# A change to a kernel

A Trainium2 kernel in Tile. Each change is traced through the code before it is run; then its result is given, and at the end why.

## The inputs

From the reference program:

~~~python
kernel_name = 'mk_gnn_resnorm_d2_gnn_r8_4a3870'
~~~

The reference program's inputs, by name, type and shape:

~~~text
x: float32 [12500, 64]
src: int32 [200000]
dst: int32 [200000]
edge_attr_32: float32 [200000, 32]
edge_type_8: int32 [200000]
L0_gnn_u: float32 [16, 32]
L0_gnn_W1: float32 [192, 64]
L0_gnn_b1: float32 [64]
L0_gnn_W2: float32 [160, 64]
L0_gnn_b2: float32 [64]
L1_gnn_fc_weight: float32 [8, 64, 64]
L1_gnn_attn_weight: float32 [8, 128, 1]
~~~

## The kernel

This version passes the check below.

~~~python
from contextlib import ExitStack
import concourse.bass as bass
import concourse.tile as tile
from concourse import mybir
from concourse._compat import with_exitstack
from concourse.bass import ds
from concourse.ap import dram_disjoint_views
from concourse.masks import make_identity
F32 = mybir.dt.float32
BF16 = mybir.dt.bfloat16
I32 = mybir.dt.int32
AF = mybir.ActivationFunctionType
OP = mybir.AluOpType
AX = mybir.AxisListType
ENG = mybir.EngineType
PSUM = bass.MemoryType.PSUM
N, E, D, DE, NR = 12500, 200000, 64, 32, 8
P = 125
EC = 128
NT = N // P
KS = 4
RE = KS * EC
S = 2
K = S * KS
RQ = 4
NCE = -(-E // EC)
NRE = -(-NCE // KS)
NRUN = -(-NRE // RQ) * RQ
NC = NRUN * KS
NG = -(-NRE // S)
W = 96
NWIN = (N + W - 1) // W
GX = 5
FIRST = 90
NSL = NG - FIRST
LAST = 6
NPT, JT, JQ = 5, 20, 4
NP = 128 * JT
MID = 3
NTAB = NPT * NP
NQ1 = 4
Q = 3 * NR + 1
C = D + 1
EPS = 1e-5
@with_exitstack
def gnn_kernel(ctx: ExitStack, tc, x, xT, xP, src, dstp, dst, et, eaT, u, W1, b1, W2, b2, fc, aw, out):
    nc = tc.nc
    consts = ctx.enter_context(tc.tile_pool(name="consts", bufs=1))
    keep = ctx.enter_context(tc.tile_pool(name="keep", bufs=1))
    dram = ctx.enter_context(tc.tile_pool(name="dram", bufs=1, space=bass.MemoryType.DRAM))
    fixed = ctx.enter_context(tc.tile_pool(name="fixed", bufs=1, space=PSUM))
    a_tab = dram.tile([NTAB, D], F32, name="a_tab")
    b_tab = dram.tile([NTAB, D], F32, name="b_tab")
    z_tab = dram.tile([N * NR, D + 1], F32, name="z_tab")
    d_tab = dram.tile([N + W, Q], BF16, name="d_tab")
    x1_tab = dram.tile([N, D], F32, name="x1_tab")
    bases = dram.tile([3, NRUN], F32, name="bases")
    rel_tab = dram.tile([NRUN, RE], BF16, name="rel_tab")
    views = {"z": z_tab, "d": d_tab, "x1": x1_tab, "out": out}
    views = {name: [*dram_disjoint_views(t[:, :], LAST), t[:, :]] for name, t in views.items()}
    def place(name, i=None):
        return views[name][max(-1, i - NG + LAST) if i is not None else -1]
    def gather(to, table, idx, chunks):
        for k in range(chunks):
            nc.gpsimd.indirect_dma_start(
                out=to[:, k, :], out_offset=None, in_=table[:, :],
                in_offset=bass.IndirectOffsetOnAxis(ap=idx[:, k:k + 1], axis=0))
        if chunks < to.shape[1]:
            nc.gpsimd.memset(to[:, chunks:, :], 0.0)
    nodes = ctx.enter_context(ExitStack())
    npool = nodes.enter_context(tc.tile_pool(name="nodes", bufs=1))
    xa = npool.tile([2 * D, NTAB], F32, name="xa")
    bpool = nodes.enter_context(tc.tile_pool(name="sources", bufs=12))
    def rows_of(table, idx, n, chunks):
        bg = bpool.tile([EC, n * KS, D], F32, name="bg")
        gather(bg, table, idx, chunks)
        return bg
    with (
        tc.tile_pool(name="pre", bufs=1) as pre,
        tc.tile_pool(name="pre_ps", bufs=1, space=PSUM) as pps,
        tc.manual_schedule(),
    ):
        NQ = NRUN // RQ
        part = [slice(k * NP, (k + 1) * NP) for k in range(NPT)]
        half = [slice(k * NP // 2, (k + 1) * NP // 2) for k in range(NPT)]
        src_h = keep.tile([EC, GX * K], I32, name="src_h")
        nc.sync.dma_start(src_h, src[:, :GX * K])
        w1x = consts.tile([2 * D, 2, D], F32, name="w1x")
        for h in range(2):
            nc.scalar.dma_start(w1x[h * D:(h + 1) * D], W1[0:2 * D, :].rearrange("(s i) o -> i s o", s=2))
        u0 = consts.tile([DE, 1], F32, name="u0")
        nc.scalar.dma_start(u0, u[0:1, :].rearrange("o c -> c o"))
        w1u = consts.tile([DE, D], F32, name="w1u")
        nc.scalar.dma_start(w1u, W1[2 * D + DE:, :])
        c1 = consts.tile([128, D], F32, name="c1")
        nc.scalar.dma_start(c1, b1.partition_broadcast(128))
        dg = pre.tile([NQ, RQ, RE], I32, name="dg")
        nc.sync.dma_start(dg, dst.rearrange("(q r) e -> q r e", r=RQ))
        for k in range(NPT):
            (nc.scalar if k == 0 or k % 2 else nc.sync).dma_start(xa[:, half[k]], xP[:, half[k]])
        w2u = consts.tile([DE, D], F32, name="w2u")
        nc.sync.dma_start(w2u, W2[2 * D:, :])
        c2 = consts.tile([P, D], F32, name="c2")
        nc.sync.dma_start(c2, b2.partition_broadcast(P))
        w1e = consts.tile([128, D], F32, name="w1e")
        nc.sync.dma_start(w1e[W:, :], W1[2 * D:2 * D + DE, :])
        dst_i = keep.tile([EC, NC], I32, name="dst_i")
        nc.sync.dma_start(dst_i, dstp)
        src_i = keep.tile([EC, NC], I32, name="src_i")
        nc.sync.dma_start(src_i, src)
        ident = consts.tile([128, 128], F32, name="ident")
        make_identity(nc, ident)
        none = consts.tile([128, 1], F32, name="none")
        nc.vector.memset(none, 0.0)
        iota = consts.tile([128, 128], F32, name="iota")
        nc.gpsimd.iota(iota, pattern=[[1, 128]], base=0, channel_multiplier=0,
                       allow_small_or_imprecise_dtypes=True)
        iota_p = consts.tile([128, 1], F32, name="iota_p")
        nc.gpsimd.iota(iota_p, pattern=[[0, 1]], base=0, channel_multiplier=1,
                       allow_small_or_imprecise_dtypes=True)
        steps = consts.tile([128, NWIN], F32, name="steps")
        nc.gpsimd.iota(steps, pattern=[[W, NWIN]], base=0, channel_multiplier=0,
                       allow_small_or_imprecise_dtypes=True)
        firsts = consts.tile([P, NT], F32, name="firsts")
        nc.gpsimd.iota(firsts, pattern=[[P, NT]], base=0, channel_multiplier=0,
                       allow_small_or_imprecise_dtypes=True)
        paces = consts.tile([1, NSL], F32, name="paces")
        nc.gpsimd.iota(paces, pattern=[[P, NSL]], base=0, channel_multiplier=0,
                       allow_small_or_imprecise_dtypes=True)
        own_rows = [rows_of(x, src_h[:, g * K:(g + 1) * K], S, K) for g in range(GX)]
        eps = consts.tile([P, 1], F32, name="eps")
        nc.vector.memset(eps, EPS)
        one_f = consts.tile([1, 1], F32, name="one_f")
        nc.vector.memset(one_f, 1.0)
        ones_row = consts.tile([1, W], BF16, name="ones_row")
        nc.vector.memset(ones_row, 1.0)
        dqs = []
        for j in range(2):
            t = keep.tile([P, Q], BF16, name=f"dq{j}")
            nc.vector.memset(t[:, 3 * NR:], 1.0)
            dqs.append(t)
        zero_q = pre.tile([W, Q], BF16, name="zero_q")
        nc.vector.memset(zero_q, 0.0)
        lo = [pre.tile([1, 2 * NG], F32, name=f"lo{i}") for i in range(2)]
        for t in lo:
            nc.vector.memset(t, float(N))
        up = [pre.tile([1, 2 * NSL], F32, name=f"up{i}") for i in range(2)]
        for t in up:
            nc.vector.memset(t, float(P))
        nc.sync.dma_start(d_tab[N:, :], zero_q)
        minus_p = consts.tile([128, 1], F32, name="minus_p")
        nc.vector.tensor_scalar_mul(minus_p, iota_p, -1.0)
        psc = fixed.tile([128, 512], F32, name="psc")
        nc.vector.tensor_copy(psc[:, :W], iota[:, :W])
        iota_n, iota_r = psc[:EC, :W], psc[:EC, :NR]
        def common(c, wu):
            n = c.shape[0]
            ps = pps.tile([128, D], F32, name="ps_c", tag="ps_ab0", bufs=3)
            nc.tensor.matmul(ps[:n], u0.to_broadcast([DE, n]), wu, start=True, stop=True)
            nc.vector.tensor_add(c, c, ps[:n])
        low = pre.tile([NQ, RQ], F32, name="low")
        nc.vector.tensor_reduce(low, dg, AX.X, OP.min)
        nc.sync.dma_start(bases[0].rearrange("(q r) -> q r", r=RQ), low)
        base_b = keep.tile([EC, NRUN], F32, name="base_b")
        nc.sync.dma_start(base_b, bases[0].partition_broadcast(EC))
        dr = pre.tile([NQ, RQ, RE], BF16, name="dr")
        nc.vector.tensor_sub(dr, dg, low.unsqueeze(2).to_broadcast([NQ, RQ, RE]))
        nc.sync.dma_start(rel_tab.rearrange("(q r) e -> q r e", r=RQ), dr)
        high = pre.tile([NQ, RQ], F32, name="high")
        nc.vector.tensor_reduce(high, dg, AX.X, OP.max)
        nc.vector.tensor_sub(high, high, low)
        past = pre.tile([NQ, RQ, NWIN], F32, name="past")
        nc.vector.tensor_tensor(past, steps[:NQ, None, :].to_broadcast([NQ, RQ, NWIN]),
                                high.unsqueeze(2).to_broadcast([NQ, RQ, NWIN]), OP.is_le)
        count = pre.tile([NQ, RQ], F32, name="count")
        nc.vector.tensor_reduce(count, past, AX.X, OP.add)
        nc.sync.dma_start(bases[1].rearrange("(q r) -> q r", r=RQ), count)
        begun = pre.tile([NQ, RQ, NT], F32, name="begun")
        nc.vector.tensor_tensor(begun, firsts[:NQ, None, :].to_broadcast([NQ, RQ, NT]),
                                low.unsqueeze(2).to_broadcast([NQ, RQ, NT]), OP.is_le)
        at = pre.tile([NQ, RQ], F32, name="at")
        nc.vector.tensor_reduce(at, begun, AX.X, OP.add)
        nc.vector.tensor_scalar(at, at, -1.0, float(P), OP.add, OP.mult)
        nc.sync.dma_start(bases[2].rearrange("(q r) -> q r", r=RQ), at)
        both = pre.tile([1, 3, NRUN], F32, name="both")
        nc.sync.dma_start(both, bases.rearrange("(o s) r -> o s r", o=1))
        common(c1, w1u)
        def tables(k):
            b_k = pre.tile([128, JT, D], F32, name="b_s", bufs=3)
            a_k = pre.tile([128, JT, D], F32, name="a_s", bufs=3)
            for i in range(0, JT // 2, JQ):
                n = min(JQ, JT // 2 - i)
                ps = [pps.tile([128, JQ, 2, D], F32, name=f"ps_ab{h}", bufs=3) for h in range(2)]
                for j in range(n):
                    at = k * NP // 2 + (i + j) * 128
                    for h in range(2):
                        rows = slice(h * D, (h + 1) * D)
                        nc.tensor.matmul(ps[h][:, j, :, :], xa[rows, at:at + 128], w1x[rows, :, :], start=True, stop=True)
                for h in range(2):
                    mine = slice(2 * i + h, 2 * (i + n), 2)
                    nc.scalar.copy(b_k[:, mine, :], ps[h][:, :n, 1, :])
                    nc.vector.tensor_add(a_k[:, mine, :], ps[h][:, :n, 0, :], c1[:, None, :].to_broadcast([128, n, D]))
            nc.scalar.dma_start(b_tab[part[k], :].rearrange("(p j) d -> p j d", j=JT), b_k)
            nc.sync.dma_start(a_tab[part[k], :].rearrange("(p j) d -> p j d", j=JT), a_k)
            nc.scalar.copy(xa[D:, half[k]], none[D:].to_broadcast([D, NP // 2]))
            nc.scalar.copy(xa[D:, half[NPT - 1].stop:][:, half[k]], none[D:].to_broadcast([D, NP // 2]))
        for k in range(MID):
            tables(k)
        aws = []
        for j in range(4):
            t = npool.tile([128, S, D], F32, name=f"aw{j}")
            nc.scalar.copy(t[W:, :, :], w1e[W:, None, :].to_broadcast([DE, S, D]))
            aws.append(t)
        et_i = keep.tile([EC, NC], I32, name="et_i")
        w2x = consts.tile([2 * D, D], F32, name="w2x")
        fcw = consts.tile([2 * D, NR, D], F32, name="fcw")
        wsd = consts.tile([D, 2, NR], F32, name="wsd")
        awb = consts.tile([D, 2, NR, D], F32, name="awb")
        loads = [(et_i, et), (w2x, W2[0:2 * D, :]), *((fcw[h * D:(h + 1) * D], fc.rearrange("r i o -> i r o")) for h in range(2))]
        loads += [(awb[:, s, :, :], aw[:, s * D:(s + 1) * D].partition_broadcast(D)) for s in range(2)]
        loads += [(xa[:D, p:p + 2500], xT[:, p:p + 2500]) for p in range(0, N, 2500)]
        rel = keep.tile([EC, NC], F32, name="rel")
        nc.vector.tensor_sub(
            rel.rearrange("p (r k) -> p r k", k=KS), dst_i.rearrange("p (r k) -> p r k", k=KS),
            base_b.unsqueeze(2).to_broadcast([EC, NRUN, KS]))
        row_i = keep.tile([EC, NC], I32, name="row_i")
        def later():
            nc.vector.scalar_tensor_tensor(row_i, src_i, float(NR), et_i, OP.mult, OP.add)
            for s in range(2):
                nc.vector.tensor_mul(awb[:, s, :, :], awb[:, s, :, :], fcw[:D])
                nc.vector.tensor_reduce(wsd[:, s, :], awb[:, s, :, :], AX.X, OP.add)
        base_row = keep.tile([1, NRUN], I32, name="base_row")
        count_row = keep.tile([1, NRUN], I32, name="count_row")
        rest = keep.tile([1, 1], I32, name="rest")
        slot_row = keep.tile([1, NSL], I32, name="slot_row")
        nc.vector.tensor_copy(base_row, both[:, 0, :])
        nc.vector.tensor_copy(count_row, both[:, 1, :])
        more = pre.tile([1, 1], F32, name="more")
        nc.vector.tensor_reduce(more, both[:, 1, :], AX.X, OP.max)
        one = pre.tile([1, 1], F32, name="one")
        nc.vector.tensor_scalar(one, more, 1.5, None, OP.is_lt)
        nc.vector.tensor_reduce(lo[0][:, :NG - 1], both[:, 2, S:].rearrange("o (g s) -> o g s", s=S), AX.X, OP.min)
        step = 1
        while step < NG:
            nc.vector.tensor_tensor(lo[1][:, :NG], lo[0][:, :NG], lo[0][:, step:step + NG], OP.min)
            lo.reverse()
            step *= 2
        nc.vector.scalar_tensor_tensor(up[0][:, NSL:], lo[0][:, FIRST:NG], one, paces, OP.mult, OP.subtract)
        step = 1
        while step < NSL:
            nc.vector.tensor_tensor(up[1][:, NSL:], up[0][:, NSL:], up[0][:, NSL - step:2 * NSL - step], OP.min)
            up.reverse()
            step *= 2
        done = pre.tile([1, NSL], F32, name="done")
        nc.vector.scalar_tensor_tensor(done, up[0][:, NSL:], float(P), paces, OP.min, OP.add)
        nc.vector.tensor_scalar(rest, done[:, NSL - 1:], float(N), None, OP.is_lt)
        nc.vector.tensor_scalar(slot_row, done, -float(P), 0.0, OP.add, OP.max)
        for k in range(MID, NPT):
            tables(k)
        common(c2, w2u)
    def window_of(row, at, *engines):
        return nc.values_load(row[0:1, at], engines=engines, min_val=0, max_val=N - 1,
                              skip_runtime_bounds_check_because="a destination, so a node")
    def values(row, engine, most):
        return list(nc.values_load_multi_w_load_instructions(
            row, engines=[engine], min_val=0, max_val=most,
            skip_runtime_bounds_check_because="each is of a node")[1])
    def any_left():
        return nc.values_load(rest[0:1, 0:1], min_val=0, max_val=1)
    def anew(edges, node):
        with tc.For_i(0, NRUN) as r:
            n = nc.values_load(count_row[0:1, ds(r, 1)], min_val=1, max_val=NWIN)
            with tc.For_i(0, n) as w:
                edges(r, w)
        with tc.For_i(0, N, P) as n0:
            node(nc.s_assert_within(n0, 0, N - P, skip_runtime_bounds_check_because="the first node of a tile"))
    def spread(psum, row, n):
        if row.shape[0] == W:
            return row
        ps = psum.tile([W, n, 512], F32, name="ps_row")
        for s in range(n):
            nc.tensor.matmul(ps[:, s, :RE], ones_row, row[:, s, :], start=True, stop=True)
        return ps[:, :, :RE]
    def choose(work, rel_of, n, bufs=2):
        oh = work.tile([EC, n * KS, W], F32, name="oh", bufs=bufs)
        nc.vector.tensor_tensor(oh, iota_n[:, None, :].to_broadcast([EC, n * KS, W]),
                                rel_of.unsqueeze(2).to_broadcast([EC, n * KS, W]), OP.is_equal)
        return oh
    def further(work, r, w):
        chunks = ds(r * KS, KS)
        idx = work.tile([EC, KS], I32, name="x_idx")
        nc.vector.tensor_copy(idx, src_i[:, chunks])
        rl = work.tile([EC, KS], F32, name="x_rel")
        nc.vector.tensor_scalar(rl, dst_i[:, chunks], base_b[:, ds(r, 1)], None, OP.subtract)
        nc.vector.tensor_scalar(rl, rl, steps[:, ds(w, 1)], None, OP.subtract)
        row_i = work.tile([1, RE], I32, name="x_row_i")
        nc.sync.dma_start(row_i, dst[ds(r, 1), :])
        nc.vector.tensor_scalar(row_i, row_i, base_b[0:1, ds(r, 1)], None, OP.subtract)
        row = work.tile([1, 1, RE], BF16, name="x_row")
        nc.vector.tensor_scalar(row[:, 0, :], row_i, steps[0:1, ds(w, 1)], None, OP.subtract)
        base = nc.s_assert_within(
            window_of(base_row, ds(r, 1), ENG.DVE, ENG.SP, ENG.Activation) + w * W, 0, N - 1,
            skip_runtime_bounds_check_because="the window holds a destination of the run")
        return idx, rl, row, base
    def sum0(work, psum, n, raw, bg_of, rel_of, row_of, ea_of, wins_of, aw_t, xa=xa):
        row = row_of()
        cb = work.tile([128, n, RE], F32, name="cb", bufs=4)
        nc.sync.dma_start(cb[W:, :, :], ea_of.rearrange("r c e -> c r e"))
        for s, b in enumerate(wins_of(ENG.SP)):
            nc.sync.dma_start(aw_t[:W, s, :], a_tab[ds(b, W), :])
        bg = bg_of()
        yield
        ps_row = spread(psum, row, n)
        if raw:
            bT = work.tile([D, n, RE], F32, name="bT", bufs=3)
            turned = psum.tile([D, n, KS, EC], F32, name="turned")
            for s in range(n):
                for i in range(KS):
                    nc.tensor.transpose(turned[:, s, i, :], bg[:, s * KS + i, :], ident)
                nc.scalar.copy(bT[:, s, :], turned[:, s, :, :].rearrange("d i e -> d (i e)"))
        yield
        nc.vector.tensor_scalar(cb[:W, :, :], ps_row, iota_p[:W], None, OP.is_equal)
        yield
        pm = psum.tile([EC, n * KS, D], F32, name="pm")
        for k in range(n * KS):
            s, i = divmod(k, KS)
            nc.tensor.matmul(pm[:, k, :], cb[:, s, i * EC:(i + 1) * EC], aw_t[:, s, :], start=True, stop=not raw)
            if raw:
                nc.tensor.matmul(pm[:, k, :], bT[:, s, i * EC:(i + 1) * EC], w1x[:D, 1, :], start=False, stop=True)
        oh = choose(work, rel_of, n)
        yield
        msg = work.tile([EC, n * KS, D], F32, name="msg")
        if raw:
            nc.scalar.activation(msg, pm, AF.Relu)
        else:
            nc.vector.tensor_add(msg, pm, bg)
            nc.scalar.activation(msg, msg, AF.Relu)
        yield
        pa = psum.tile([128, n, W], F32, name="pa")
        for k in range(n * KS):
            s, i = divmod(k, KS)
            nc.tensor.matmul(pa[D:, s, :], msg[:, k, :], oh[:, k, :], start=(i == 0), stop=(i == KS - 1))
        yield
        wins = wins_of(ENG.DVE)
        yield
        for s, b in enumerate(wins):
            mine = xa[D:, ds(b, W)]
            nc.vector.tensor_add(mine, mine, pa[D:, s, :])
    def parts(work, v, to, shape):
        rest = work.tile(shape, F32, name="rest")
        nc.vector.tensor_copy(to(0), v)
        nc.vector.tensor_sub(rest, v, to(0))
        nc.vector.tensor_copy(to(1), rest)
        nc.vector.tensor_sub(to(2), rest, to(1))
    def finish0(work, psum, n0_of, dq, xa=xa, i=None, bank="pz"):
        at = n0_of(ENG.SP)
        xn = work.tile([P, D], F32, name="xn", bufs=6)
        nc.sync.dma_start(xn, x[ds(at, P), :])
        yield
        n0 = n0_of(ENG.DVE)
        yield
        xs = work.tile([2 * D, P], F32, name="xs")
        nc.vector.tensor_copy(xs, xa[:, ds(n0, P)])
        yield
        po = psum.tile([P, D], F32, name="po")
        nc.tensor.matmul(po, xs, w2x, start=True, stop=True)
        yield
        y = work.tile([P, D], F32, name="y")
        nc.vector.tensor_add(y, po, c2)
        nc.vector.scalar_tensor_tensor(y, y, 0.0, xn, OP.max, OP.add)
        st = work.tile([P, nc.vector.BN_STATS_DIM], F32, name="ln_st")
        nc.vector.bn_stats(out=st, in_=y)
        mv = work.tile([P, nc.vector.BN_AGGR_DIM], F32, name="ln_mv")
        nc.vector.bn_aggr(out=mv, in_=st)
        v = work.tile([P, 1], F32, name="ln_v1")
        nc.scalar.activation(v, mv[:, 1:2], AF.Sqrt, bias=eps)
        yield
        nc.vector.reciprocal(v, v)
        x1 = work.tile([P, 2, D], F32, name="x1")
        nc.vector.tensor_scalar(x1, y[:, None, :].to_broadcast([P, 2, D]), mv[:, 0:1], v, OP.subtract, OP.mult)
        nc.sync.dma_start(place("x1", i)[ds(at, P), :], x1[:, 0, :])
        yield
        pz = psum.tile([128, 2, 512], F32, name=bank)
        px = pz[:, 1, 256:256 + P]
        nc.tensor.transpose(px, x1.rearrange("p h d -> p (h d)"), ident[:P, :P])
        yield
        x1T = work.tile([2 * D, P], F32, name="x1T")
        nc.vector.tensor_copy(x1T, px)
        yield
        for h in range(2):
            rows = slice(h * D, (h + 1) * D)
            nc.tensor.matmul(pz[:P, h, :256], x1T[rows], fcw[rows, h * NR // 2:(h + 1) * NR // 2, :], start=True, stop=True)
        yield
        pw = psum.tile([P, D], F32, name="pw")
        nc.tensor.matmul(pw[:, :2 * NR], x1T[:D], wsd.rearrange("d s r -> d (s r)"), start=True, stop=True)
        yield
        z = work.tile([P, NR, D + 1], F32, name="z", bufs=3)
        nc.scalar.copy(z[:, :, :D].rearrange("p (h r) d -> p h r d", h=2),
                       pz[:P, :, :256].rearrange("p h (r d) -> p h r d", d=D))
        nc.vector.tensor_copy(z[:, :, D], pw[:, :NR])
        nc.sync.dma_start(
            place("z", i)[ds(at * NR, P * NR), :].rearrange("(p r) c -> p (r c)", r=NR),
            z.rearrange("p r c -> p (r c)"))
        parts(work, pw[:, NR:2 * NR], lambda i: dq[:, i * NR:(i + 1) * NR], [P, NR])
        nc.sync.dma_start(place("d", i)[ds(at, P), :], dq)
    def slot(i):
        return lambda engine: nc.values_load(
            slot_row[0:1, i - FIRST:i - FIRST + 1], engines=[engine], min_val=0, max_val=N - P,
            skip_runtime_bounds_check_because="the first node of a tile")
    def span(g):
        n = min(S, NRE - g * S)
        return n, min(n * KS, NCE - g * K), slice(g * K, g * K + n * KS)
    def row_load(work, g):
        def load():
            n = span(g)[0]
            row = work.tile([W, n, RE], BF16, name="row", bufs=4)
            nc.sync.dma_start(row.rearrange("p s e -> p (s e)"),
                              rel_tab[g * S:g * S + n, :].rearrange("s e -> (s e)").partition_broadcast(W))
            return row
        return load
    def wins_load(g):
        return lambda engine: values(base_row[0:1, g * S:g * S + span(g)[0]], engine, N - 1)
    def all_of(pieces):
        for _ in pieces:
            pass
    class Banks:
        def __init__(self, pool, tags={}, **bufs):
            self.pool, self.tags, self.bufs = pool, tags, bufs
        def tile(self, shape, dt, name):
            return self.pool.tile(shape, dt, name=name, tag=self.tags.get(name, name), bufs=self.bufs.get(name, 1))
    groups, slots = {}, {}
    def group(g):
        if 0 <= g < NG:
            next(groups[g], None)
    def node(i):
        if i in slots:
            next(slots[i], None)
    def in_order(pieces):
        for piece in pieces.split():
            {"g": group, "n": node, "s": scaled}[piece[0]](NG + int(piece[1:]))
    def scaled(i):
        next(scales[i], None)
    with (
        tc.tile_pool(name="l0", bufs=2) as work,
        tc.tile_pool(name="l0_ps", bufs=1, space=PSUM) as pool,
        tc.manual_schedule(),
    ):
        psum = Banks(pool, {"po": "small", "pw": "small", "turned": "pz"})
        for i in range(-3, NG - 2):
            g = i + 3
            if g < NG:
                n, chunks, c = span(g)
                bg_of = (lambda g=g: own_rows[g]) if g < GX else (
                    lambda c=c, n=n, chunks=chunks: rows_of(b_tab, src_i[:, c], n, chunks))
                groups[g] = sum0(work, psum, n, g < GX, bg_of, rel[:, c], row_load(work, g),
                                 eaT[g * S:g * S + n], wins_load(g), aws[g % 4])
            if FIRST <= g < NG:
                slots[g] = finish0(work, psum, slot(g), dqs[g % 2], i=g, bank="ps_row" if g == NG - 1 else "pz")
            group(i + 3)
            if i >= 2 and loads:
                nc.scalar.dma_start(*loads.pop(0))
            if i == 20:
                later()
            node(i + 3)
            node(i - 2)
            group(i)
            node(i - 1)
            node(i - 2)
            group(i)
            group(i + 2)
            group(i)
            node(i)
            node(i - 1)
            node(i - 2)
            node(i - 1)
            group(i)
            node(i)
            node(i - 1)
            group(i + 3)
            group(i + 1)
            node(i)
        in_order("""
            n-4 n-3 n-3 g-2 g-1 g-2 g-2 n-4 g-1 g-2 n-1 n-2 n-2 n-4 g-1 g-1 g-1 n-2 n-1 n-3
            n-2 n-3 n-1 n-3 n-1 n-3 n-2 n-1 n-3 n-2 n-2 n-1 n-1 n-2 n-2 n-2 n-1 n-1 n-1""")
    nodes.close()
    def sums_of(pool):
        acc = pool.tile([C, N + W], F32, name="acc")
        top = pool.tile([C, N + W], F32, name="top")
        for t in (acc, top):
            nc.scalar.copy(t, none[:C].to_broadcast([C, N + W]))
        return acc, top
    sums = ctx.enter_context(ExitStack())
    acc, top = sums_of(sums.enter_context(tc.tile_pool(name="late", bufs=1)))
    def sum1(work, psum, n, chunks, idx, rel_of, et_of, row_of, wins_of, odd=0):
        row = row_of()
        dw = work.tile([W, n, Q], BF16, name="dw", bufs=4)
        for s, b in enumerate(wins_of(ENG.SP)):
            nc.sync.dma_start(dw[:, s, :], d_tab[ds(b, W), :])
        zg = work.tile([EC, n * KS, C], F32, name="zg", bufs=5)
        gather(zg, z_tab, idx, chunks)
        yield
        off = work.tile([W, n, RE], BF16, name="off")
        nc.scalar.activation(off, spread(psum, row, n), AF.Abs, bias=minus_p[:W])
        yield
        yield
        ohT = work.tile([W, n, RE], BF16, name="ohT", bufs=4)
        nc.scalar.activation(ohT, off, AF.Relu, bias=1.0, scale=-1.0)
        yield
        pq = psum.tile([EC, n * KS, Q], F32, name="pq")
        for k in range(n * KS):
            s, i = divmod(k, KS)
            nc.tensor.matmul(pq[:, k, :], ohT[:, s, i * EC:(i + 1) * EC], dw[:, s, :], start=True, stop=True)
        yield
        oh = choose(work, rel_of, n, bufs=3)
        yield
        er = work.tile([EC, n * KS, NR], F32, name="er")
        nc.vector.tensor_tensor(er, iota_r[:, None, :].to_broadcast([EC, n * KS, NR]),
                                et_of.unsqueeze(2).to_broadcast([EC, n * KS, NR]), OP.is_equal)
        ed = work.tile([EC, n * KS, 3, NR], F32, name="ed")
        nc.vector.tensor_tensor(ed, pq[:, :, :3 * NR].rearrange("p k (j r) -> p k j r", j=3),
                                er.unsqueeze(2).to_broadcast([EC, n * KS, 3, NR]), OP.mult)
        e = work.tile([EC, n * KS], F32, name="e")
        nc.vector.tensor_reduce(e, ed.rearrange("p k j r -> p k (j r)"), AX.X, OP.add)
        yield
        nc.vector.tensor_add(e, e, zg[:, :, D])
        score = psc[:EC, W + odd * K:W + odd * K + n * KS]
        nc.vector.scalar_tensor_tensor(score, e, 0.0, pq[:, :, 3 * NR], OP.max, OP.mult)
        half = KS // 2
        by_run, es = oh.rearrange("p (s i) w -> p s i w", s=n), score.rearrange("p (s i) -> p s i", s=n)
        oe = work.tile([EC, n, half, W], F32, name="oe")
        other = psc[:EC, 128:128 + n * half * W].rearrange("p (s i w) -> p s i w", s=n, i=half)
        for to, i in ((oe, slice(0, half)), (other, slice(half, KS))):
            nc.vector.tensor_mul(to, by_run[:, :, i, :], es[:, :, i].unsqueeze(3).to_broadcast([EC, n, half, W]))
        t = work.tile([EC, n, W], F32, name="t")
        nc.vector.tensor_max(other[:, :, 1, :], oe[:, :, 1, :], other[:, :, 1, :])
        nc.vector.tensor_max(t, oe[:, :, 0, :], other[:, :, 0, :])
        nc.vector.tensor_max(t, t, other[:, :, 1, :])
        yield
        pt = psum.tile([128, n * (EC + W)], F32, name="pt")
        tt = pt[:W, :n * EC].rearrange("p (s e) -> p s e", s=n)
        rows = pt[:C, n * EC:].rearrange("p (s w) -> p s w", s=n)
        for s in range(n):
            nc.tensor.transpose(tt[:, s, :], t[:, s, :], ident[:EC, :EC])
        yield
        wins, wins_a = wins_of(ENG.DVE), wins_of(ENG.Activation)
        yield
        m = work.tile([W, n], F32, name="m")
        nc.vector.tensor_reduce(m, tt, AX.X, OP.max)
        for s in range(n):
            nc.tensor.matmul(rows[:, s, :], m[:, s:s + 1].to_broadcast([W, C]), ident[:W, :W],
                             start=True, stop=True)
        yield
        most = work.tile([C, n, W], F32, name="most")
        d = work.tile([C, n, W], F32, name="d")
        for s in range(S):
            if s < n:
                nc.vector.tensor_max(most[:, s, :], top[:, ds(wins[s], W)], rows[:, s, :])
                nc.vector.tensor_sub(d[:, s, :], top[:, ds(wins[s], W)], most[:, s, :])
                nc.scalar.copy(top[:, ds(wins_a[s], W)], most[:, s, :])
            yield
        pb = psum.tile([128, 2 * n * W + n + 3 * n * KS], F32, name="pb")
        factor, sums = (pb[:C, j * n * W:(j + 1) * n * W].rearrange("c (s w) -> c s w", s=n) for j in range(2))
        column = pb[:W, 2 * n * W:2 * n * W + n]
        pm = pb[:, 2 * n * W + n:].rearrange("p (k j) -> p k j", j=3)
        for s in range(n):
            nc.tensor.matmul(column[:, s:s + 1], most[0:1, s, :], one_f, start=True, stop=True)
        yield
        mq = work.tile([W, n, 3], BF16, name="mq")
        parts(work, column, lambda i: mq[:, :, i], [W, n])
        yield
        for k in range(n * KS):
            s, i = divmod(k, KS)
            nc.tensor.matmul(pm[:, k, :], ohT[:, s, i * EC:(i + 1) * EC], mq[:, s, :], start=True, stop=True)
        yield
        em = work.tile([EC, n * KS], F32, name="em")
        nc.vector.tensor_reduce(em, pm, AX.X, OP.add)
        nc.vector.tensor_sub(em, score, em)
        nc.scalar.activation(factor, d, AF.Exp)
        wz = work.tile([EC, n * KS, C], F32, name="wz")
        nc.scalar.activation(wz[:, :, D], em, AF.Exp)
        for k in range(n * KS):
            nc.scalar.activation(wz[:, k, :D], zg[:, k, :D], AF.Copy, scale=wz[:, k, D:])
        yield
        for k in range(n * KS):
            s, i = divmod(k, KS)
            nc.tensor.matmul(sums[:, s, :], wz[:, k, :], oh[:, k, :], start=(i == 0), stop=(i == KS - 1))
        yield
        for s, b in enumerate(wins):
            mine = acc[:, ds(b, W)]
            nc.vector.tensor_mul(mine, mine, factor[:, s, :])
            nc.vector.tensor_add(mine, mine, sums[:, s, :])
    def finish1(work, psum, n0_of, y_of, tell=lambda n0: None):
        n0 = n0_of(ENG.SP)
        xn = work.tile([P, D], F32, name="xn1", bufs=5)
        nc.sync.dma_start(xn, x1_tab[ds(n0, P), :])
        tell(n0)
        yield
        n0 = n0_of(ENG.Activation)
        own = work.tile([C, P], F32, name="own")
        nc.scalar.copy(own, acc[:, ds(n0, P)])
        yield
        pl = psum.tile([P, C], F32, name="pl")
        nc.tensor.transpose(pl, own, ident[:C, :C])
        yield
        y, mv = y_of()
        den = work.tile([P, 1], F32, name="den")
        nc.vector.tensor_scalar_max(den, pl[:, D:], 1e-30)
        nc.vector.reciprocal(den, den)
        nc.vector.scalar_tensor_tensor(y, pl[:, :D], den, xn, OP.mult, OP.add)
        st = work.tile([P, nc.vector.BN_STATS_DIM], F32, name="ln_st")
        nc.vector.bn_stats(out=st, in_=y)
        nc.vector.bn_aggr(out=mv, in_=st)
    def scale1(work, n0s, y, mv, js=(None,), last=False):
        n = len(n0s)
        v = work.tile([P, n], F32, name="ln_v")
        nc.scalar.activation(v, mv[:, :n, 1], AF.Sqrt, bias=eps)
        if not last:
            back = work.tile([1, 1], F32, name="back")
            nc.scalar.activation(back, none[:1], AF.Exp)
        yield
        nc.vector.reciprocal(v, v)
        shift = work.tile([P, n], F32, name="ln_shift")
        nc.vector.scalar_tensor_tensor(shift, mv[:, :n, 0], -1.0, v, OP.mult, OP.mult)
        yield
        for j, (n0, i) in enumerate(zip(n0s, js)):
            nc.scalar.activation(y[:, j, :], y[:, j, :], AF.Identity, bias=shift[:, j:j + 1], scale=v[:, j:j + 1])
            nc.sync.dma_start(place("out", i)[ds(n0, P), :], y[:, j, :])
    with (
        tc.tile_pool(name="l1", bufs=2) as work,
        tc.tile_pool(name="l1_ps", bufs=1, space=PSUM) as pool,
        tc.manual_schedule(),
    ):
        psum = Banks(pool, pq=2, pb=2)
        groups, slots, ys, scales, places = {}, {}, {}, {}, {}
        def y_of(i):
            q, at = divmod(i - FIRST, NQ1)
            if at == 0:
                ys[q] = (work.tile([P, NQ1, D], F32, name="y1"),
                         work.tile([P, NQ1, nc.vector.BN_AGGR_DIM], F32, name="ln_mv"))
            return ys[q][0][:, at, :], ys[q][1][:, at, :]
        for i in range(-3, NG - 2):
            g = i + 3
            if g < NG:
                n, chunks, c = span(g)
                groups[g] = sum1(work, psum, n, chunks, row_i[:, c], rel[:, c], et_i[:, c],
                                 row_load(work, g), wins_load(g), g % 2)
            if i >= FIRST:
                slots[i] = finish1(work, psum, slot(i), lambda i=i: y_of(i), lambda n0, i=i: places.update({i: n0}))
            group(i + 3)
            node(i)
            group(i)
            group(i - 1)
            group(i + 2)
            group(i + 1)
            group(i + 2)
            node(i - 3)
            group(i)
            group(i)
            group(i + 2)
            group(i - 1)
            group(i - 1)
            group(i + 1)
            group(i)
            group(i)
            group(i - 1)
            group(i - 2)
            group(i - 1)
            group(i)
            node(i - 3)
            for q in scales:
                next(scales[q], None)
            group(i)
            node(i - 2)
            for q in scales:
                next(scales[q], None)
            q, at = divmod(i - 3 - FIRST, NQ1)
            if i - 3 >= FIRST and at == NQ1 - 1:
                js = range(i - 3 - at, i - 2)
                scales = {q: scale1(work, [places[j] for j in js], *ys[q], js)}
                next(scales[q])
        some = any_left()
        for i in (NG - 2, NG - 1):
            slots[i] = finish1(work, psum, slot(i), lambda i=i: y_of(i), lambda n0, i=i: places.update({i: n0}))
        q = (NSL - 1) // NQ1
        first = FIRST + q * NQ1
        def batch(q, js):
            yield from scale1(work, [places[j] for j in js], *ys[q], js, last=True)
        scales = {NG: batch(q - 1, range(first - NQ1, first)), NG + 1: batch(q, range(first, NG))}
        in_order("""
            g-3 g-2 g-3 g-2 g-1 g-3 g-3 g-1 g-2 g-2 g-2 g-4 g-2 g-1 n-2 g-2 g-3 g-1 g-2 g-2 n-5 g-1 g-2 g-1
            g-1 n-4 n-5 g-2 n-4 g-1 g-3 n-4 g-1 g-1 n-3 g-1 g-2 g-1 g-2 n-2 g-1 n-3 n-3 n-1 s0 n-2 n-2 g-1
            g-1 n-1 n-1 s0 s0 n-1 s1 s1 s1""")
    sums.close()
    with tc.For_i(0, some):
        with (
            tc.tile_pool(name="r0", bufs=1) as work,
            tc.tile_pool(name="r0_ps", bufs=1, space=PSUM) as psum,
        ):
            xr = work.tile([2 * D, N + W], F32, name="xr")
            nc.sync.dma_start(xr[:D, :N], xT)
            nc.scalar.copy(xr[D:, :], none[D:].to_broadcast([D, N + W]))
            awr = work.tile([128, 1, D], F32, name="awr")
            nc.scalar.copy(awr[W:, 0, :], w1e[W:, :])
            def edges0(r, w):
                idx, rl, row, base = further(work, r, w)
                bg = work.tile([EC, KS, D], F32, name="bg")
                def bg_of():
                    gather(bg, b_tab, idx, KS)
                    return bg
                all_of(sum0(work, psum, 1, False, bg_of, rl, lambda: row, eaT[ds(r, 1)], lambda engine: [base],
                            awr, xr))
            anew(edges0, lambda at: all_of(finish0(work, psum, lambda engine: at, dqs[0], xr)))
        with (
            tc.tile_pool(name="r1", bufs=1) as work,
            tc.tile_pool(name="r1_ps", bufs=1, space=PSUM) as psum,
        ):
            acc, top = sums_of(work)
            def edges1(r, w):
                idx, rl, row, base = further(work, r, w)
                chunks = ds(r * KS, KS)
                etx = work.tile([EC, KS], I32, name="x_et")
                nc.vector.tensor_copy(etx, et_i[:, chunks])
                nc.vector.tensor_copy(idx, row_i[:, chunks])
                all_of(sum1(work, psum, 1, KS, idx, rl, etx, lambda: row, lambda engine: [base]))
            def node1(at):
                y = work.tile([P, 1, D], F32, name="y1")
                mv = work.tile([P, 1, nc.vector.BN_AGGR_DIM], F32, name="ln_mv")
                all_of(finish1(work, psum, lambda engine: at, lambda: (y[:, 0, :], mv[:, 0, :])))
                all_of(scale1(work, [at], y, mv))
            anew(edges1, node1)
def kernel(x, src, dst, edge_attr_32, edge_type_8, L0_gnn_u, L0_gnn_W1, L0_gnn_b1, L0_gnn_W2,
           L0_gnn_b2, L1_gnn_fc_weight, L1_gnn_attn_weight):
    import numpy as np
    import concourse.bacc as bacc
    from concourse.bass_utils import run_bass_kernel_spmd
    x, src, dst, ea, et = (np.asarray(a) for a in (x, src, dst, edge_attr_32, edge_type_8))
    more = NC * EC - E
    srcp, etp, dstp, dstr = (np.pad(a, (0, more), mode="edge") for a in (src, et, dst, dst))
    dstp[E:] = 1 << 20
    by_chunk = [a.reshape(NC, EC).T for a in (srcp, dstp, etp)]
    eap = np.pad(ea, ((0, more), (0, 0)))
    given = {
        "x": x,
        "xT": x.T,
        "xP": np.pad(x, ((0, NTAB - N), (0, 0))).reshape(NPT, 128, JT // 2, 2, D).transpose(3, 4, 0, 2, 1).reshape(
            2 * D, NTAB // 2),
        "src": by_chunk[0],
        "dstp": by_chunk[1],
        "dst": dstr.reshape(NRUN, RE),
        "et": by_chunk[2],
        "eaT": eap.reshape(NRUN, RE, DE).transpose(0, 2, 1),
        "u": L0_gnn_u,
        "W1": L0_gnn_W1,
        "b1": L0_gnn_b1,
        "W2": L0_gnn_W2,
        "b2": L0_gnn_b2,
        "fc": L1_gnn_fc_weight,
        "aw": np.asarray(L1_gnn_attn_weight)[:, :, 0],
    }
    nc = bacc.Bacc("TRN2", target_bir_lowering=False, num_devices=1)
    arrays, args = {}, []
    for name, a in given.items():
        a = np.ascontiguousarray(a)
        arrays[f"in_{name}"] = a
        args.append(nc.dram_tensor(f"in_{name}", a.shape, mybir.dt.from_np(a.dtype), kind="ExternalInput").ap())
    args.append(nc.dram_tensor("out", (N, D), F32, kind="ExternalOutput").ap())
    with tile.TileContext(nc) as tc:
        gnn_kernel(tc, *args)
    r = run_bass_kernel_spmd(nc, [arrays], core_ids=[0])
    return r.results[0]["out"]
~~~

## The check

Each version is built for the chip and then run in the instruction-level simulator with its race detector on. The run must end, and the outputs must be finite and agree with the reference within bounds. A version can fail by a data race, a semaphore race, a deadlock, NaN or inf, wrong values, a read of memory that it has not written, or a refusal by the build. The simulator fills memory that was never written with NaN and refuses most reads of bytes that still belong to an earlier tile. Tile gives a tile its slot at its first write; tiles of one tag take their slots in the order in which the code first writes them, while other ready work may be reordered; a deadlock over slots is found when the kernel is built.

## Change 1, to the kernel above

~~~diff
--- before.py
+++ after.py
@@ -511,7 +511,7 @@
             s, i = divmod(k, KS)
             nc.tensor.matmul(pq[:, k, :], ohT[:, s, i * EC:(i + 1) * EC], dw[:, s, :], start=True, stop=True)
         yield
-        oh = choose(work, rel_of, n, bufs=3)
+        oh = choose(work, rel_of, n, bufs=4)
         yield
         er = work.tile([EC, n * KS, NR], F32, name="er")
         nc.vector.tensor_tensor(er, iota_r[:, None, :].to_broadcast([EC, n * KS, NR]),
@@ -630,7 +630,7 @@
         tc.tile_pool(name="l1_ps", bufs=1, space=PSUM) as pool,
         tc.manual_schedule(),
     ):
-        psum = Banks(pool, pq=2, pb=2)
+        psum = Banks(pool, pq=2, pb=3)
         groups, slots, ys, scales, places = {}, {}, {}, {}, {}
         def y_of(i):
             q, at = divmod(i - FIRST, NQ1)
@@ -647,13 +647,13 @@
             if i >= FIRST:
                 slots[i] = finish1(work, psum, slot(i), lambda i=i: y_of(i), lambda n0, i=i: places.update({i: n0}))
             group(i + 3)
-            node(i)
+            node(i - 1)
             group(i)
             group(i - 1)
             group(i + 2)
             group(i + 1)
             group(i + 2)
-            node(i - 3)
+            node(i - 4)
             group(i)
             group(i)
             group(i + 2)
@@ -663,21 +663,23 @@
             group(i)
             group(i)
             group(i - 1)
+            group(i - 3)
             group(i - 2)
-            group(i - 1)
+            group(i)
+            node(i - 4)
+            for q in scales:
+                next(scales[q], None)
             group(i)
             node(i - 3)
             for q in scales:
                 next(scales[q], None)
-            group(i)
-            node(i - 2)
-            for q in scales:
-                next(scales[q], None)
-            q, at = divmod(i - 3 - FIRST, NQ1)
-            if i - 3 >= FIRST and at == NQ1 - 1:
-                js = range(i - 3 - at, i - 2)
+            q, at = divmod(i - 4 - FIRST, NQ1)
+            if i - 4 >= FIRST and at == NQ1 - 1:
+                js = range(i - 4 - at, i - 3)
                 scales = {q: scale1(work, [places[j] for j in js], *ys[q], js)}
                 next(scales[q])
+        for q in scales:
+            all_of(scales[q])
         some = any_left()
         for i in (NG - 2, NG - 1):
             slots[i] = finish1(work, psum, slot(i), lambda i=i: y_of(i), lambda n0, i=i: places.update({i: n0}))
@@ -687,7 +689,7 @@
             yield from scale1(work, [places[j] for j in js], *ys[q], js, last=True)
         scales = {NG: batch(q - 1, range(first - NQ1, first)), NG + 1: batch(q, range(first, NG))}
         in_order("""
-            g-3 g-2 g-3 g-2 g-1 g-3 g-3 g-1 g-2 g-2 g-2 g-4 g-2 g-1 n-2 g-2 g-3 g-1 g-2 g-2 n-5 g-1 g-2 g-1
+            n-3 n-6 g-5 g-4 n-6 n-5 g-3 g-2 g-3 g-2 g-1 g-3 g-3 g-1 g-2 g-2 g-2 g-4 g-2 g-1 n-2 g-2 g-3 g-1 g-2 g-2 n-5 g-1 g-2 g-1
             g-1 n-4 n-5 g-2 n-4 g-1 g-3 n-4 g-1 g-1 n-3 g-1 g-2 g-1 g-2 n-2 g-1 n-3 n-3 n-1 s0 n-2 n-2 g-1
             g-1 n-1 n-1 s0 s0 n-1 s1 s1 s1""")
     sums.close()
~~~

### Trace

1. Hunks in order.
   - `choose(..., bufs=4)`: tag `oh`, SBUF, 3 to 4 slots in `l1`, and also in `r1`.
   - `pb=3`: PSUM tag `pb`, 2 to 3 slots.
   - `node(i)` becomes `node(i - 1)`, and `node(i - 3)` becomes `node(i - 4)`: `xn1`, `pl`.
   - The end of the loop body: one `group(i - 1)` goes, `group(i - 3)` comes; node calls there are now i-4, i-3; the scale batch is keyed on i-4.
   - After the loop: `all_of(scales[q])` for each pending batch.
   - The `in_order` text gains six pieces in front.

2. PSUM space. In `l1` the row tile has W partitions, so `spread` returns it and no `ps_row` exists. `pq` is 8·25·4 = 800 B, one bank, two slots. `pt` holds 448 floats and `pl` 65, one bank each. `pb` holds 384+2+24 = 410 floats = 1640 B, one bank, now three slots. With `psc`: 2+1+1+3+1 = 8 banks of 8. It fits exactly.

3. SBUF space, in bytes per partition, padded to 32. NRUN=392, NC=1568, NG=196, NSL=106, NWIN=131.
   - consts: w1x 512, five 256 B tiles 1280, ident and iota 1024, steps 544, firsts 416, paces 448, ones_row 192, w2x 256, fcw 2048, wsd 64, awb 4096, six scalars 192: 11072.
   - keep: src_h 160, five 6272 B tiles 31360, dq 128, three 1568 B rows 4704, rest and slot_row 480: 36832.
   - late: 2·50400 = 100800.
   - l1: row 8192, dw 512, zg 10400, off 4096, ohT 8192, oh 4·3072 = 12288, er 512, ed 1536, e 64, oe 3072, t 1536, m 64, most and d 3072, mq, rest and em 192, wz 4160, xn1 1280, own 1024, den and ln_st 128, y1 2048, four small tags 256: 62624.
   - Sum 211328. The Trainium skill (SBUF) gives about 208 KiB usable, leaving about 1,500. `nodes`, `sources`, `pre` and `l0` are closed by then. In `r1` one pool of mostly single slots grows by 1536 B without `late`.

4. Segments of `sum1`, split at its yields: s1 loads, s2 off, s3 empty, s4 ohT, s5 pq, s6 oh, s7 er/ed/e, s8 score and t, s9 pt, s10 wins, s11 rows, s12 and s13 most/top, s14 pb column, s15 mq, s16 pm, s17 exponentials and wz, s18 sums, s19 acc. That is 19. New calls per group: one at i+3, three at i+2, two at i+1, seven at i, four at i-1, one at i-2, one at i-3 = 19. The missing `group(i - 1)` is replaced by `group(i - 3)`.

5. Middle trip i, in order: s1(i+3), s7(i), s14(i-1), s2(i+2), s5(i+1), s3(i+2), s8 and s9(i), s4(i+2), s15 and s16(i-1), s6(i+1), s10 and s11(i), s17(i-1), s19(i-3), s18(i-2), s12(i), s13(i). Does any tag need more slots than it has?
   - `pb`: s14(i-1) precedes s19(i-3), so i-1, i-2, i-3 live: three of three. It takes the slot of i-4, closed last trip.
   - `oh`: s6(i+1) precedes s18(i-2): four live of four.
   - `wz`: s17(i-1) precedes s18(i-2): two of two.
   - `zg`: i+3 to i-1, five of five; `ohT`: i+2 to i-1, four of four; `pq`: two of two.
   - `score` by parity: s8(i) writes one parity while i-1's is read in s17; that of i-2 was read a trip ago.
   - `d` and `most`: read in s17 and s14 of the next trip, before the next s12.
   None waits on a later release.

6. Is the bank of `pb` still sound with s17 and s18 a trip apart? `factor` is written by ScalarE, then `sums` starts with `start=(i == 0)`. The Trainium skill (PSUM) says the start clears bits, not data, so `factor` survives. `column` and `pm` groups are already closed and read in s15 and s17; the two `sums` columns run one after the other.

7. Order on `top` and `acc`. s12 and s13 stay in trip g, so `top` advances group by group. s19 runs at trip g+3, also in group order; `factor` multiplications are in the same order as before. No rescaling is skipped.

8. `finish1` has four segments: xn load, own copy, transpose, y. For slot j: `node(i - 1)` at j+1, `node(i - 3)` at the end of j+3, the two `node(i - 4)` at j+4. Does the own copy see group j's sums? s19(j) is issued in trip j+3 as `group(i - 3)`, ahead of `node(i - 3)`; Tile orders ScalarE's read of `acc` after VectorE's write. `xn1` lives for i-1 to i-4, four of five slots. `own` and `pl` are read in the next trip and same trip.

9. Scale batches. A batch of slots ends when (i-94)%4 = 3; slot i-4 has had its y in that trip, so `ys` and `places` are filled. The next two advances come in the next trip. Last trip is i = 193: slot 189, (189-90)%4 = 3, so batch 24 is created there with one segment done. `for q in scales: all_of(scales[q])` issues the other two before `scales` is rebound. Without it those rows would be lost; that line closes it.

10. State at the tail, with NG = 196. Remaining segments: g-1 15 (s5 on), g-2 13 (s7 on), g-3 6 (s14 on), g-4 2, g-5 1. Nodes: n-6 2, n-5 3, n-4 3, n-3 4, n-2 4, n-1 4. The new list counts: g-1 6+8+1 = 15; g-2 10+3 = 13; g-3 5+1 = 6; g-4 2; g-5 1; n-6 2; n-5 2+1 = 3; n-4 3; n-3 1+3 = 4; n-2 1+3 = 4; n-1 1+3 = 4; s0 3; s1 3. All match.

11. Tail order. `g-5` (s19 of 191) precedes `n-5`'s own copy. The second `g-4` (s19 of 192) precedes the first `n-4`. The last `g-3` precedes the second `n-3`. The last `g-2` precedes the second `n-2`. The last `g-1` precedes the second `n-1`. Slots: pb(194) follows s19(191), pb(195) follows s19(192); oh(195) follows s18(191); wz(193) and wz(194) follow s18 of 191 and 192; pt(195) follows s13(194). First `s0` follows n-3's y, so slots 190 to 193 are complete; `s1` follows n-1's y. `n-6`'s y opens the third-last `y1`, slot of batch 23, finished.

12. Registers: `wins` on VectorE now lives from s10 in trip g to s19 in trip g+3, so four groups of two instead of three. The Trainium skill does not say how many registers an engine has; eight is a small rise.

13. Weighing. No missing order, lost segment or short tag is found. The riskiest new access is the own copy of `acc`, closed by `group(i - 3)` issued before `node(i - 3)` and by the matching tail. The remaining doubt is the about 1,500 B of SBUF left and the full eight banks, a build refusal if some reserve is uncounted. The forecast is a pass.

Verdict before the run: it passes the check (chance of passing: 87 in 100).

### Result

The version passed the check.

## Why change 1 passed

A near version deadlocked:

~~~text
DeadlockException: Deadlock detected!
Tile dw_18991 (needed by I-18997, InstDMACopy from kernel.py::498) is waiting for a slot of tag 'dw' (without tag= or offset=, a tile's tag is its name) of pool 'l1' (bufs=4); all of that tag's slots are held by dw_18475, dw_18596, dw_18725, dw_18858.
Tile zg_18733 (needed by I-18736, InstDMACopy from kernel.py::65) is waiting for a slot of tag 'zg' (without tag= or offset=, a tile's tag is its name) of pool 'l1' (bufs=5); all of that tag's slots are held by zg_18304, zg_18343, zg_18393, zg_18483, zg_18604.
[cut]
~~~

From that version to this one:

~~~diff
--- before.py
+++ after.py
@@ -512,5 +512,5 @@
             nc.tensor.matmul(pq[:, k, :], ohT[:, s, i * EC:(i + 1) * EC], dw[:, s, :], start=True, stop=True)
         yield
-        oh = choose(work, rel_of, n, bufs=3)
+        oh = choose(work, rel_of, n, bufs=4)
         yield
         er = work.tile([EC, n * KS, NR], F32, name="er")
~~~

The tag that the near version breaks is `oh`. In one trip of the `l1` loop, `choose` first writes the tile of group i+1. Only later does `group(i - 2)` issue the `sums` matmuls, the last readers of the `oh` of group i-2. The tiles of i+1, i, i-1 and i-2 are then live together: four, which `oh = choose(work, rel_of, n, bufs=4)` provides.

The near version differs only in `bufs=3`. The tile of i+1 must then wait for that of i-2. The likely cycle: VectorE waits at `choose`. The `m` of group i comes after it on VectorE. TensorE's `rows` matmuls read that `m` and are written before the `sums` matmuls that would free the slot.

The printed message names downstream waits: `dw` with its four slots held and `zg` with its five, by groups that can no longer advance. It does not print `oh`, as it is cut, but that line is the only difference. The rule comes from the code's order and the stated slot rule: a tile whose slot is freed only by work stuck behind its own first write never gets it. The build found the deadlock, so there was no program for the chip.

The trace in hindsight. The forecast was right. Step 5 decided it: "s6(i+1) precedes s18(i-2): four live of four" is the count that the near version breaks.

Step 11 is false in "opens the third-last `y1`": `n-6` is slot 190, batch (190-90)//4 = 25, and the last batch is (106-1)//4 = 26, so that `y1` is the second-last. Its slot is still that of batch 23, so the conclusion stands.

The recounts agree: 19 segments, 211328 B with about 1,500 left, eight PSUM banks, and every tail count. Step 12 rested on a guess about registers. The result settles that doubt and the space doubt of step 13 for the build; it settles nothing about the chip.

To carry over. When a software-pipelined loop moves a tile's last reader to a later trip, list the written order of first writes and last reads in one middle trip and count the groups live at the new first write. Under `tc.manual_schedule()`, each tag needs at least that many slots where its release is written, on its engine, behind work that waits on the new tile.
